# A change to a kernel

A Trainium2 kernel in Tile. Each change is traced through the code before it is run; then its result is given, and at the end why.

## The inputs

From the reference program:

~~~python
kernel_name = 'mk_hybrid_d2_jaxref_r8_e64ec9'
~~~

The reference program's inputs, by name, type and shape:

~~~text
L0_attn_a_hidden_states: float32 [4, 1024, 128]
L0_attn_a_Wq: float32 [128, 128]
L0_attn_a_Wf: float32 [128, 128]
L0_attn_a_Wi: float32 [128, 128]
L0_attn_a_Wo: float32 [128, 128]
L0_attn_b_Wq: float32 [128, 128]
L0_attn_b_Wk: float32 [128, 128]
L0_attn_b_Wv: float32 [128, 1024]
L0_attn_b_Wo: float32 [1024, 128]
L0_ffn_gate_weight: float32 [8, 128]
L0_ffn_ln_gamma: float32 [128]
L0_ffn_ln_beta: float32 [128]
L0_ffn_wi: float32 [8, 128, 512]
L0_ffn_wo: float32 [8, 512, 128]
L0_ffn_conf_w1: float32 [64, 128]
L0_ffn_conf_b1: float32 [64]
L0_ffn_conf_w2: float32 [1, 64]
L0_ffn_conf_b2: float32 [1]
L0_ffn_comp_w: float32 [1, 128]
L0_ffn_comp_b: float32 [1]
L1_attn_a_Wq: float32 [128, 128]
L1_attn_a_bq: float32 [128]
L1_attn_a_Wk: float32 [128, 128]
L1_attn_a_bk: float32 [128]
L1_attn_a_Wv: float32 [128, 128]
L1_attn_a_bv: float32 [128]
L1_attn_a_Wo: float32 [128, 128]
L1_attn_a_bo: float32 [128]
L1_attn_b_W_attn: float32 [128, 384]
L1_attn_b_b_attn: float32 [384]
L1_attn_b_W_proj: float32 [128, 128]
L1_attn_b_b_proj: float32 [128]
L1_attn_b_temperature: float32 [1]
L1_ffn_w1_w: float32 [512, 128]
L1_ffn_w1_s: float32 [512]
L1_ffn_w2_w: float32 [512, 128]
L1_ffn_w2_s: float32 [512]
L1_ffn_h1_w: float32 [512, 512]
L1_ffn_h1_s: float32 [512]
L1_ffn_h2_w: float32 [512, 512]
L1_ffn_h2_s: float32 [512]
L1_ffn_w3_w: float32 [128, 512]
L1_ffn_w3_s: float32 [128]
~~~

## The kernel

This version passes the check below. Parts that the changes do not touch are left out, as marked.

~~~python
import math
from collections import deque
from contextlib import ExitStack, contextmanager
from functools import partial
import numpy as np
import concourse.bass as bass
import concourse.tile as tile
from concourse import mybir
from concourse._compat import with_exitstack
from concourse.masks import make_identity
F32 = mybir.dt.float32
I32 = mybir.dt.int32
# ... lines 13 to 16 left out
P = 128
B, T = 4, 1024
NB = T // P
NT = B * NB
H = 16
DK = P // H
NE, CAP, NI = 8, 256, 512
NSLOT = NE * CAP
NH = 512
NEAR = 2 * NB + 4
EPS = 1e-5
BIG = 1e30
class Core:
    def __init__(self, ctx: ExitStack, tc: tile.TileContext):
        self.tc, self.nc = tc, tc.nc
        nc = tc.nc
        self.const = ctx.enter_context(tc.tile_pool(name="const", bufs=1))
        self.x = self.const.tile([P, NT, P], F32, name="x")
        self.ident = self.const.tile([P, P], F32, name="ident")
        make_identity(nc, self.ident)
        self.ones = self.const.tile([P, P], F32, name="ones")
        nc.gpsimd.memset(self.ones, 1.0)
        self.turn = 0
    @contextmanager
    def psum(self, name, singles, doubles):
        space = bass.MemoryType.PSUM
        with (
            self.tc.tile_pool(name=f"{name}_ps1", bufs=singles, space=space) as self.ps1,
            self.tc.tile_pool(name=f"{name}_ps2", bufs=doubles, space=space) as self.ps2,
        ):
            yield
# ... lines 48 to 57 left out
    def transpose(self, dst, srcs, scale=None):
        for i in range(0, len(srcs), 4):
            part = srcs[i : i + 4]
            ps = self.bank()
            for j, src in enumerate(part):
                self.nc.tensor.transpose(ps[:, j * P : (j + 1) * P], src, self.ident)
            n = len(part) * P
            if scale is None:
                self.evacuate(dst[:, i * P : i * P + n], ps[:, :n])
            else:
                self.nc.scalar.activation(dst[:, i * P : i * P + n], ps[:, :n], AF.Copy, scale=scale)
    def layernorm(self, pool, dst, src, n, scalar=False):
# ... lines 70 to 85 left out
        if scalar:
            nc.vector.scalar_tensor_tensor(c, mv[:, :, 0], -1.0, r, ALU.mult, ALU.mult)
            for t in range(n):
                nc.scalar.activation(
                    dst[:, t, :], src[:, t, :], AF.Identity, bias=c[:, t : t + 1], scale=r[:, t : t + 1]
# ... lines 91 to 96 left out
    def normed(self, pool, b, bufs=2):
        xn = pool.tile([P, NB, P], F32, tag="xn", name="xn", bufs=bufs)
        self.layernorm(pool, xn, self.x[:, b * NB : (b + 1) * NB, :], NB)
        xnT = pool.tile([P, T], F32, tag="xnT", name="xnT")
        self.transpose(xnT, [xn[:, t, :] for t in range(NB)])
        return xnT
    def load(self, pool, name, ap, engine=None):
        t = pool.tile(list(ap.shape), F32, tag=name, name=name)
        (engine or self.nc.sync).dma_start(t, ap)
        return t
    def add_to_x(self, t, ps):
        self.nc.vector.tensor_add(self.x[:, t, :], self.x[:, t, :], ps)
def gated_linear_attention(k: Core, wqf_d, wi_d, wo_rep_d, x_d, prepare, after):
    nc, tc = k.nc, k.tc
    scale = DK ** (-0.5)
    with tc.tile_pool(name="gla_w", bufs=1) as wp, tc.tile_pool(name="gla", bufs=2) as pool:
        for b in range(B):
# ... lines 114 to 117 left out
            if b == 0:
                wqf = k.load(wp, "gla_wqf", wqf_d, nc.scalar)
                wi = k.load(wp, "gla_wi", wi_d, nc.scalar)
                wo_rep = k.load(wp, "gla_wo", wo_rep_d, nc.scalar)
        wi_rep = wp.tile([P, DK, P], F32, name="wi_rep")
        cols = wi.rearrange("p (h j) -> p h j", j=DK)
        for j in range(DK):
            nc.gpsimd.tensor_copy(
                wi_rep[:, j, :].rearrange("p (h c) -> p h c", c=DK),
                cols[:, :, j : j + 1].to_broadcast([P, H, DK]),
            )
        prepare()
        ready = {}
        def front(b):
# ... lines 132 to 134 left out
            xnT = pool.tile([P, T], F32, tag="xnT", name="xnT")
# ... lines 136 to 138 left out
            for t in range(0, NB, 2):
# ... lines 140 to 159 left out
                for g in range(4):
                    nc.scalar.activation(e[:, g, :], e[:, g, :], AF.Copy, scale=ssum[:, g : g + 1])
                yield
            qT = pool.tile([P, T], F32, tag="qT", name="qT")
            k.transpose(qT, [sm[:, t, 0, :] for t in range(NB)], scale)
            aT = pool.tile([P, T], F32, tag="aT", name="aT")
            k.transpose(aT, [sm[:, t, 1, :] for t in range(NB)], 1.0)
            kT = pool.tile([P, T], F32, tag="kT", name="kT")
            nc.scalar.activation(kT, aT, AF.Copy, bias=1.0, scale=-1.0)
            ready[b] = xnT, qT, aT, kT
            yield
        def values(b, j):
            v = k.banks()
            for c in range(2):
                nc.tensor.matmul(
                    v[:, c * 512 : (c + 1) * 512],
                    lhsT=wi_rep[:, j, :],
                    rhs=ready[b][0][:, c * 512 : (c + 1) * 512],
# ... lines 178 to 181 left out
        columns = [(b, j) for b in range(B) for j in range(DK)]
        following = iter(())
        for _ in front(0):
# ... lines 185 to 187 left out
        for n in range(len(columns) + 2):
            if n < len(columns):
                b, j = columns[n]
                _, qT, aT, kT = ready[b]
                v = coming
                u = pool.tile([P, T], F32, tag="u", name="u")
# ... lines 194 to 201 left out
                if j == DK - 1:
# ... lines 203 to 205 left out
                s = pool.tile([P, T], F32, tag="s", name="s", bufs=4)
# ... lines 207 to 209 left out
                for _ in range(3):
                    next(following, None)
            if n >= 2:
# ... lines 213 to 216 left out
                for t in range(NB):
                    cut = slice(t * P, (t + 1) * P)
                    nc.tensor.matmul(
                        out[b][:, cut], lhsT=s[:, cut], rhs=wo_rep[:, j, :], start=(j == 0 and t % 4 == 0),
                        stop=(j == DK - 1), skip_group_check=True,
                    )
                if j == DK - 1:
                    rows = k.x[:, b * NB : (b + 1) * NB, :].rearrange("p t d -> p (t d)")
                    nc.vector.tensor_add(rows, rows, out.pop(b))
                    for _ in following:
                        pass
                    following = after(pool, b)
        for _ in following:
            pass
class Experts:
    def __init__(self, k: Core, pool, dram, gateT_d, gamma_d, beta_d, wi_d, wo_d):
        nc = k.nc
        self.gateT = k.load(pool, "gateT", gateT_d)
        self.gamma = k.load(pool, "gamma", gamma_d)
        self.beta = k.load(pool, "beta", beta_d)
        self.wi_d, self.wo_d = wi_d, wo_d
        self.less = pool.tile([P, NE], F32, name="less")
        nc.gpsimd.iota(
            self.less, [[1, NE]], base=-NE, channel_multiplier=0, allow_small_or_imprecise_dtypes=True
        )
        self.spare = pool.tile([P, NT], F32, name="spare")
        nc.gpsimd.iota(
            self.spare, [[P, NT]], base=NSLOT, channel_multiplier=1, allow_small_or_imprecise_dtypes=True
        )
        self.before = pool.tile([P, P], F32, name="before")
        nc.gpsimd.affine_select(
            out=self.before, in_=k.ones, pattern=[[1, P]], compare_op=ALU.is_ge, fill=0.0,
            base=-1, channel_multiplier=-1,
        )
        self.carry = pool.tile([P, NE, NB], F32, name="carry")
        nc.gpsimd.memset(self.carry, 1.0)
        nc.gpsimd.memset(self.carry[:, :, 0:1], 0.0)
        self.taken = pool.tile([P, NE], F32, name="taken")
        self.weight = pool.tile([P, NT], F32, name="weight")
        self.slot = pool.tile([P, NT], I32, name="slot")
        self.slots = dram.tile([NSLOT + NT * P, P], F32, name="slots")
        self.sent = []
        self.answers = [dram.tile([NSLOT, P], F32, name=f"answers{i}") for i in range(2)]
        zero = pool.tile([P, P], F32, name="zero")
        nc.gpsimd.memset(zero, 0.0)
        for i in range(NSLOT // P):
            nc.scalar.dma_start(self.slots[i * P : (i + 1) * P, :], zero)
    def load(self, k: Core, pool):
        return [
            (
                k.load(pool, f"wi{e}", self.wi_d[e]),
                k.load(pool, f"wo{e}", self.wo_d[e].rearrange("(c p) h -> p c h", p=P)),
            )
            for e in range(NE)
        ]
def dispatch(k: Core, m: Experts, pool, name, b, tags):
# ... lines 273 to 278 left out
    if b == 0:
        nc.vector.memset(m.taken, 0.0)
        m.sent.clear()
# ... lines 282 to 308 left out
    for to, i in ((z, 1), (x, 0)):
        for t in range(NB):
            nc.scalar.activation(
                to[:, t, :], x[:, t, :], AF.Identity, bias=shift[:, i, t : t + 1], scale=r[:, i, t : t + 1]
            )
        yield
    zT = pool.tile([P, T], F32, tag=tags[1], name="zT", bufs=1)
    for i in range(0, NB, 4):
        ps = k.bank()
        for j in range(4):
            nc.tensor.transpose(ps[:, j * P : (j + 1) * P], z[:, i + j, :], k.ident)
        nc.scalar.activation(zT[:, i * P : (i + 4) * P], ps, AF.Identity, bias=m.beta, scale=m.gamma)
# ... lines 321 to 331 left out
    top_b = top.unsqueeze(2).to_broadcast(shape)
    less_b = m.less.unsqueeze(1).to_broadcast(shape)
# ... lines 334 to 338 left out
    nc.vector.tensor_tensor(onehot, less_b, who.unsqueeze(2).to_broadcast(shape), ALU.is_equal)
# ... lines 340 to 343 left out
    ps = k.bank()
# ... lines 345 to 369 left out
    base = tile_of("base")
    nc.vector.tensor_scalar(base, who, float(NE), float(CAP), ALU.add, ALU.mult)
    spare = m.spare[:, cut]
    to = tile_of("to")
    nc.vector.tensor_add(to, base, rank)
    nc.vector.tensor_sub(to, to, spare)
    nc.vector.tensor_mul(to, to, keep)
    nc.vector.tensor_add(to, to, spare)
    to_i = pool.tile([P, NB], I32, tag="d_to_i", name="d_to_i", bufs=2)
    nc.vector.tensor_copy(to_i, to)
    nc.vector.tensor_mul(rank, rank, keep)
    nc.vector.tensor_add(base, base, rank)
    nc.vector.tensor_copy(m.slot[:, cut], base)
    yield
    for t in range(NB):
# ... lines 385 to 390 left out
        k.tc.declare_no_dep(sent.ins, group=f"sent_{name}", reason="rows of their own")
# ... lines 392 to 395 left out
def experts(k: Core, m: Experts, which, weights, pool):
    nc, x = k.nc, k.x
    answers = m.answers[which]
    for e, (wi, wo) in enumerate(weights):
        rows = slice(e * CAP, (e + 1) * CAP)
        given = pool.tile([P, CAP // P, P], F32, tag="given", name="given", bufs=NE)
        load = nc.sync.dma_start(given, m.slots[rows, :].rearrange("(a p) f -> p a f", p=P))
# ... lines 403 to 407 left out
        ps = k.bank()
        for a in range(CAP // P):
            nc.tensor.transpose(ps[:, a * P : (a + 1) * P], given[:, a, :], k.ident)
# ... lines 411 to 424 left out
        for a in range(CAP // P):
            for c in range(NI // P):
                nc.tensor.matmul(
                    ops[:, a * P : (a + 1) * P],
                    lhsT=hid[:, c, a * P : (a + 1) * P],
                    rhs=wo[:, c, :],
# ... lines 431 to 435 left out
        nc.scalar.dma_start(answers[rows, :].rearrange("(a p) f -> p a f", p=P), answer)
# ... lines 437 to 440 left out
            out_offset=None,
            in_=answers,
            in_offset=bass.IndirectOffsetOnAxis(ap=m.slot[:, t : t + 1], axis=0),
        )
        nc.vector.scalar_tensor_tensor(
            x[:, t, :], got, m.weight[:, t : t + 1], x[:, t, :], ALU.mult, ALU.add
        )
class Pairs:
    def __init__(self, k: Core, pool, dram, name, held, near):
        nc = k.nc
        self.k, self.name, self.at, self.held = k, name, near, held
        self.rows = 62
        self.q = [pool.tile([P, T], F32R, name=f"{name}_q{i}") for i in range(held)]
        self.k_ = [pool.tile([P, T], F32R, name=f"{name}_k{i}") for i in range(held)]
        for t in self.q:
# ... lines 456 to 499 stand in the diff
        q = self.q[n % self.held][rows, queries]
        kk = self.k_[n % self.held][rows, keys]
        lhsT, rhs = (q, kk) if stationary == "q" else (kk, q)
        self.k.nc.tensor.matmul(out, lhsT=lhsT, rhs=rhs, start=True, stop=stop, skip_group_check=True)
    def hide(self, ps, g):
        for a in range(2):
            part = self.halves[64 * g : 64 * g + 64, a]
            self.k.nc.tensor.matmul(
                ps, lhsT=part[:, 0, :], rhs=part[:, 1, :], start=False, stop=(a == 1),
                skip_group_check=True,
            )
    def maxima(self, n, pool, steps):
        k, nc = self.k, self.k.nc
        nm = pool.tile([P, 2, 2, NB], F32, tag="nm", name="nm", bufs=3)
        for i, c in steps:
            cols = min(512, (i + 1) * P - 512 * c)
            for g in range(2):
# ... lines 517 to 521 left out
                to = nm[:, c, g, i : i + 1]
                if i < 4 * (c + 1):
                    junk = pool.tile([P, 512], F32, tag="junk", name="junk", bufs=1)
                    nc.vector.tensor_tensor_reduce(
                        junk[:, :cols], ps[:, :cols], self.mask[:, 512 - cols :], -1.0, 3e38,
                        ALU.add, ALU.min, to,
                    )
                else:
                    nc.vector.tensor_reduce(to, ps[:, :cols], AX.X, ALU.max, negate=True)
            yield
        nc.vector.tensor_tensor(nm[:, 0, :, 4:], nm[:, 0, :, 4:], nm[:, 1, :, 4:], ALU.min)
        def finish():
            ps = k.bank()
            nc.tensor.transpose(ps[:16, :P], nm[:, 0].rearrange("p g i -> p (g i)"), k.ident)
# ... lines 536 to 539 left out
            for g in range(2):
                for r, part in enumerate((hi, lo)):
                    at = 64 * g + self.rows + r
                    nc.sync.dma_start(
                        self.q[n % self.held].bitcast(F32)[at : at + 1, :].rearrange("o (i c) -> o i c", c=P),
                        part.bitcast(F32)[g * NB : (g + 1) * NB, :],
# ... lines 546 to 549 left out
def softmax_attention(k: Core, pairs: Pairs, work, ps_e, scale, maxima, prologue, consume, hold, beside):
    nc = k.nc
    per = H // 2
    count = B * per
    def all_maxima():
        finish = None
        for n in range(count):
            pieces = maxima(n)
            next(pieces)
# ... lines 559 to 561 left out
            finish = yield from pieces
# ... lines 563 to 565 left out
    def some(n=1):
        for _ in range(min(n, len(later))):
# ... lines 568 to 570 left out
    for n in range(4):
        pairs.load(n)
    for _ in range(len(BY_QUERY) * 3):
        next(ahead, None)
    late = None
    for first in range(0, count, 2):
        if first % per == 2 and first // per + 1 < B:
            prologue(first // per + 1)
        for n in (first + 4, first + 5):
            if n < count:
                pairs.load(n)
        for c, j in BY_KEY:
# ... lines 583 to 585 left out
            for i in range(2):
                n = first + i
                ps = ps_e.tile([P, 2, 512], F32, tag="scores", name="scores")
                for g in range(2):
                    pairs.product(
# ... lines 591 to 593 left out
                if j >= 4 * c:
                    for g in range(2):
                        pairs.hide(ps[:, g, :P], g)
                tag = "e_first" if hold and j == 0 else "e"
                e = work.tile([P, 2, 512], F32, tag=tag, name=tag)
                nc.scalar.activation(e[:, :, :w], ps[:, :, :w], AF.Exp, scale=scale)
# ... lines 600 to 608 left out
    for part in late:
        later.extend(part() or ())
# ... lines 611 to 614 left out
def causal_attention(k: Core, pairs: Pairs, wq_d, wk_d, wv_d, wo_d, after):
# ... lines 616 to 618 left out
    with (
        tc.tile_pool(name="ca", bufs=1) as one,
        tc.tile_pool(name="ca_s", bufs=2) as two,
        tc.tile_pool(name="ca_e", bufs=4) as work,
        tc.tile_pool(name="ca_ps", bufs=4, space=space) as k.ps1,
        tc.tile_pool(name="ca_pse", bufs=1, space=space) as ps_e,
        tc.tile_pool(name="ca_pso", bufs=1, space=space) as ps_o,
    ):
        wq = k.load(one, "ca_wq", wq_d)
        wk = k.load(one, "ca_wk", wk_d)
        wv = k.load(one, "ca_wv", wv_d)
        wo = k.load(one, "ca_wo", wo_d)
        normal = {}
        def prologue(b):
            xnT = k.normed(two, b, 1)
            normal[b] = xnT
            for which, w in enumerate((wq, wk)):
                hi = two.tile([P, T], F32R, tag="hi", name="hi", bufs=1)
                lo = two.tile([P, T], F32R, tag="lo", name="lo", bufs=1)
# ... lines 638 to 643 left out
                pairs.lay_out(b, which, hi, lo)
# ... lines 645 to 647 left out
        held = {}
        def values(b, r):
            v = two.tile([P, NB, 4, dv], F32, tag="v", name="v")
            held[b, r] = v
            def piece(t):
                ps = k.bank()
                for i in range(2):
                    nc.tensor.matmul(
                        ps[:, i * 256 : (i + 1) * 256],
                        lhsT=normal[b][:, (t + i) * P : (t + i + 1) * P],
                        rhs=wv[:, r * 256 : (r + 1) * 256],
# ... lines 659 to 662 left out
        def project(b, r, c, ctxt):
            acc = held["acc", c]
            ps = k.bank()
            for i in range(2):
                nc.tensor.matmul(ps, lhsT=wo[:, r, i, :], rhs=ctxt[:, i, :], start=(i == 0), stop=(i == 1))
# ... lines 668 to 671 left out
        def add(b, c):
            ps = k.bank()
            for t in range(4):
                cut = slice(t * P, (t + 1) * P)
                nc.tensor.transpose(ps[:, cut], held["acc", c][:, cut], k.ident)
            at = b * NB + 4 * c
            rows = k.x[:, at : at + 4, :].rearrange("p t d -> p (t d)")
            nc.vector.tensor_add(rows, rows, ps)
        beside = deque()
        def follow(b):
            pieces = after(two, b)
            beside.extend([lambda: None, *([lambda: next(pieces, None)] * 12)])
        def consume(b, r, c, j, es):
            skip = max(j - 4 * c, 0) * P
            if j == 0:
                held["o"] = [ps_o.tile([P, 512], F32, tag=f"o{i}", name=f"o{i}") for i in range(2)]
                held["e"] = es
                if r == 0:
                    held["acc", c] = two.tile([P, 512], F32, tag=f"acc{c}", name=f"acc{c}", bufs=1)
            outs, v = held["o"], held[b, r]
            total = held["e"]
# ... lines 693 to 695 left out
            def product(which):
                for i in range(4):
                    nc.tensor.matmul(
                        outs[which][32 * i : 32 * i + 32, skip:],
                        lhsT=v[:, j, i, 32 * which : 32 * which + 32],
                        rhs=es[i // 2][:, i % 2, : 512 - skip],
# ... lines 702 to 707 left out
            def second():
                product(1)
                if j:
                    for i in range(2):
                        to = total[i][:, :, skip:]
                        nc.gpsimd.tensor_add(to, to, es[i][:, :, : 512 - skip])
# ... lines 714 to 728 left out
                def invert(t):
                    part = raw[:, 2, t * P : (t + 1) * P]
                    nc.vector.reciprocal(part, part)
                ctxt = two.tile([P, 2, 512], F32, tag="ctx", name="ctx")
# ... lines 733 to 741 left out
                return todo
            return first, second
        softmax_attention(
            k, pairs, work, ps_e, 1.0 / math.sqrt(DK), partial(pairs.maxima, pool=two, steps=BY_QUERY),
            prologue, consume, True, beside,
        )
def alibi_rows(k: Core, pairs: Pairs, qrows_d, krows_d):
    nc, tc = k.nc, k.tc
    with tc.tile_pool(name="aa_rows", bufs=2) as pool:
        krows = pool.tile([P, T], F32, tag="rows", name="krows")
# ... lines 752 to 774 stand in the diff
        tc.tile_pool(name="aa", bufs=1) as one,
        tc.tile_pool(name="aa_s", bufs=2) as two,
        tc.tile_pool(name="aa_e", bufs=4) as work,
        tc.tile_pool(name="aa_ps", bufs=3, space=space) as k.ps1,
# ... lines 779 to 801 stand in the diff
            for which, (w, bias) in enumerate(((wq, bq), (wk, bk))):
                hi = two.tile([P, T], F32R, tag="hi", name="hi", bufs=1)
                lo = two.tile([P, T], F32R, tag="lo", name="lo", bufs=1)
                for c in range(2):
                    cut = slice(c * 512, (c + 1) * 512)
                    ps = k.bank()
                    nc.tensor.matmul(ps, lhsT=w, rhs=xnT[:, cut], start=True, stop=True)
                    val = two.tile([P, 512], F32, tag="val", name="val")
                    if which == 0:
                        nc.vector.tensor_scalar(val, ps, bias, scale, ALU.add, ALU.mult)
                    else:
                        nc.vector.tensor_scalar(val, ps, bias, None, ALU.add)
                    nc.scalar.copy(hi[:, cut], val)
# ... lines 815 to 820 stand in the diff
                    nc.tensor.matmul(
                        ps[:, i * P : (i + 1) * P], lhsT=xnT[:, (t + i) * P : (t + i + 1) * P], rhs=wv,
                        start=True, stop=True,
                    )
                nc.scalar.copy(
                    v[:, t : t + 4, :, :DK], ps.rearrange("p (t h d) -> p t h d", t=4, d=DK)
                )
        held = {}
        def consume(b, r, c, j, es):
            skip = max(j - 4 * c, 0) * P
            end = j == 4 * c + 3
            if j == 0:
                held["o"] = ps_o.tile([P, 512], F32, tag="o", name="o")
                if r == 0:
                    held["ctx", c] = two.tile([P, 4, H, DK], F32, tag="ctx", name="ctx")
            o, ctxt, v = held["o"], held["ctx", c], vs[b % 2]
            if end:
                o_sb = two.tile([P, 512], F32, tag="o_sb", name="o_sb")
            def second():
                for i in range(4):
                    nc.tensor.matmul(
                        o[32 * i : 32 * i + 32, skip:],
                        lhsT=v[:, j, 4 * r + i, :],
                        rhs=es[i // 2][:, i % 2, : 512 - skip],
# ... lines 845 to 849 left out
                def divide():
                    ps = k.bank()
                    for i in range(4):
                        cut = slice(i * P, (i + 1) * P)
                        nc.tensor.transpose(ps[:, cut], o_sb[:, cut], k.ident)
                    got = ps.rearrange("p (t h d) -> p t h d", t=4, d=32)
                    sums = two.tile([P, 4, 4], F32, tag="sums", name="sums")
                    nc.vector.reciprocal(sums, got[:, :, :, DK])
                    nc.vector.tensor_mul(
                        ctxt[:, :, 4 * r : 4 * r + 4, :],
                        got[:, :, :, :DK],
                        sums.unsqueeze(3).to_broadcast([P, 4, 4, DK]),
# ... lines 862 to 865 left out
                def project():
                    ps = k.bank()
                    for i in range(4):
                        out = ps[:, i * P : (i + 1) * P]
                        nc.tensor.matmul(out, lhsT=cT[:, i * P : (i + 1) * P], rhs=wo, start=True, stop=False)
                        nc.tensor.matmul(out, lhsT=k.ones[0:1, :], rhs=bo, start=False, stop=True)
                    at = b * NB + 4 * c
                    rows = k.x[:, at : at + 4, :].rearrange("p t d -> p (t d)")
                    nc.vector.tensor_add(rows, rows, ps)
# ... lines 875 to 877 left out
        softmax_attention(
            k, pairs, work, ps_e, 1.0, partial(pairs.maxima, pool=two, steps=BY_QUERY), prologue, consume,
            False, deque(),
        )
class Rotary:
    def __init__(self, k: Core, pool, wq_d, bq_d, wqs_d, bqs_d, wkkv_d, bkkv_d, wo_d, bo_d, cosT_d, sinT_d, cos_d, sin_d, block_d):
        self.k = k
        self.wq = k.load(pool, "ra_wq", wq_d)
        self.wqs = k.load(pool, "ra_wqs", wqs_d)
        self.wkkv = k.load(pool, "ra_wkkv", wkkv_d)
        self.bq = k.load(pool, "ra_bq", bq_d)
        self.bqs = k.load(pool, "ra_bqs", bqs_d)
        self.bkkv = k.load(pool, "ra_bkkv", bkkv_d)
        self.wo = k.load(pool, "ra_wo", wo_d)
        self.bo = k.load(pool, "ra_bo", bo_d.partition_broadcast(P))
        self.cosT = k.load(pool, "ra_cosT", cosT_d, k.nc.scalar)
        self.sinT = k.load(pool, "ra_sinT", sinT_d, k.nc.scalar)
        self.cos = k.load(pool, "ra_cos", cos_d, k.nc.scalar)
        self.sin = k.load(pool, "ra_sin", sin_d, k.nc.scalar)
        self.block = k.load(pool, "ra_block", block_d, k.nc.scalar)
    def pieces(self, pool, b):
# ... lines 899 to 904 left out
        nc.gpsimd.tensor_add(x, x, self.bo.to_broadcast([P, NB, P]))
        xnT = pool.tile([P, T], F32, tag="ra_xnT", name="ra_xnT", bufs=1)
        k.transpose(xnT, [xn[:, t, :] for t in range(NB)])
        yield
        qT = pool.tile([P, T], F32, tag="ra_qT", name="ra_qT", bufs=1)
        for c in range(2):
            cut = slice(c * 512, (c + 1) * 512)
            ps = k.banks()
            for i, w in enumerate((self.wq, self.wqs)):
# ... lines 914 to 917 left out
            nc.vector.scalar_tensor_tensor(
                qT[:, cut], ps[:, :512], self.bq, self.cosT[:, cut], ALU.add, ALU.mult
            )
            nc.vector.scalar_tensor_tensor(
                other, ps[:, 512:], self.bqs, self.sinT[:, cut], ALU.add, ALU.mult
            )
            nc.gpsimd.tensor_add(qT[:, cut], qT[:, cut], other)
            yield
        kk = pool.tile([P, NB, P], F32, tag="ra_kk", name="ra_kk", bufs=1)
        v = pool.tile([P, NB, P], F32, tag="ra_v", name="ra_v", bufs=1)
        for t in range(NB):
            ps = k.bank()
            nc.tensor.matmul(
                ps[:, : 3 * P], lhsT=xnT[:, t * P : (t + 1) * P], rhs=self.wkkv, start=True, stop=False
# ... lines 932 to 939 stand in the diff
                yield
        ps = k.bank()
        for t in range(NB):
            nc.tensor.matmul(
                ps[:, :P], lhsT=v[:, t, :], rhs=kk[:, t, :], start=(t == 0), stop=(t == NB - 1)
            )
        vk = pool.tile([P, P], F32, tag="ra_vk", name="ra_vk", bufs=1)
        nc.vector.tensor_mul(vk, ps[:, :P], self.block)
        yield
        ps = k.bank()
        nc.tensor.matmul(ps[:, :P], lhsT=vk, rhs=self.wo, start=True, stop=True)
# ... lines 951 to 953 left out
        for i in range(0, NB, 4):
# ... lines 955 to 960 left out
            rows = x[:, i : i + 4, :].rearrange("p t d -> p (t d)")
            nc.vector.tensor_add(rows, rows, ps)
        yield
class Dense:
    def __init__(self, k: Core, weights_d):
        self.inexact = k.const.tile([1, 1], I32, name="inexact")
        self.weights_d = dict(zip(("w1", "w2", "h1", "h2", "w3"), weights_d))
    def look(self, k: Core, pool):
# ... lines 969 to 973 left out
        for i, part in enumerate(parts):
            n = part.shape[1]
            w = pool.tile([P, 512], F32, tag="ff_look", name="ff_look")
            nc.sync.dma_start(w[:, :n], part)
# ... lines 978 to 986 left out
        ps = k.bank()
        nc.tensor.transpose(ps[:1, :P], each, k.ident)
# ... lines 989 to 993 left out
    def ready(self, k: Core, pool, loads, s1_d, s2_d, t1_d, t2_d, s3_d):
        self.s1 = k.load(pool, "ff_s1", s1_d)
        self.s2 = k.load(pool, "ff_s2", s2_d)
        self.t1 = k.load(pool, "ff_t1", t1_d)
        self.t2 = k.load(pool, "ff_t2", t2_d)
        self.s3 = k.load(pool, "ff_s3", s3_d)
        self.short = {}
        for name, w in self.load(k, loads).items():
            short = pool.tile(list(w.shape), F32R, name=f"ff_{name}s")
            self.short[name] = short
            for c in range(w.shape[1]):
                k.nc.scalar.copy(short[:, c, :], w[:, c, :])
    def load(self, k: Core, pool):
        return {
            name: k.load(pool, f"ff_{name}", ap.rearrange("(c p) o -> p c o", p=P))
            for name, ap in self.weights_d.items()
        }
def dense_layer(k: Core, f: Dense, name, before=None, out_d=None):
    flag = k.nc.values_load(f.inexact[0:1, 0:1], min_val=0, max_val=1)
    with k.tc.If(flag == 0) as whole:
        dense_parts(k, f, name, True, before, out_d)
    with whole.Else():
        dense_parts(k, f, name, False, before, out_d)
def dense_parts(k: Core, f: Dense, name, exact, before, out_d):
# ... lines 1018 to 1021 left out
    with tc.tile_pool(name=f"ff_{name}{n_parts}", bufs=2) as pool, tc.tile_pool(name=f"ff_{name}{n_parts}w", bufs=1) as wp:
        w = f.short if exact else f.load(k, wp)
# ... lines 1024 to 1028 left out
        def norm(b):
# ... lines 1030 to 1033 left out
            to = parts("xnT", [P, T], 1)
            for i in range(0, NB, 4):
                ps = k.bank()
                for j in range(4):
                    nc.tensor.transpose(ps[:, j * P : (j + 1) * P], xn[:, i + j, :], k.ident)
                split([t[:, i * P : (i + 4) * P] for t in to], ps)
            normal[b] = to
            yield
        def split(to, value, pool_does=False):
            if pool_does:
                nc.gpsimd.tensor_copy(to[0], value)
            else:
                nc.scalar.copy(to[0], value)
            if exact:
                (nc.gpsimd if pool_does else nc.vector).tensor_sub(to[1], value, to[0].bitcast(F32))
        def product(ps, weights, inputs):
            steps = [(c, i) for c in range(len(inputs)) for i in range(n_parts)]
            for s, (c, i) in enumerate(steps):
                nc.tensor.matmul(
                    ps, lhsT=weights[:, c, :], rhs=inputs[c][i], start=(s == 0), stop=(s == len(steps) - 1)
                )
        def lot(n):
            b, half = divmod(n, 2)
            following = norm(b + 1) if half and b + 1 < B else iter(())
            if n == 0:
                for _ in norm(0):
# ... lines 1060 to 1062 left out
            for o in range(nc_h):
                ps = k.banks()
                for i, which in enumerate(("w1", "w2")):
                    product(
                        ps[:, i * 512 : (i + 1) * 512],
                        w[which][:, :, o * P : (o + 1) * P],
# ... lines 1069 to 1071 left out
                nc.scalar.activation(gate, ps[:, :512], AF.Silu, scale=f.s1[:, o : o + 1])
                to = gate if exact else h[0][:, o, :]
                nc.vector.scalar_tensor_tensor(
                    to, ps[:, 512:], f.s2[:, o : o + 1], gate, ALU.mult, ALU.mult
# ... lines 1076 to 1080 left out
            for which, s in (("h1", f.t1), ("h2", f.t2)):
                nxt = parts("h", [P, nc_h, 512], 3)
                for o in range(nc_h):
                    ps = k.bank()
                    product(
                        ps, w[which][:, :, o * P : (o + 1) * P],
# ... lines 1087 to 1090 left out
                    nc.scalar.activation(val, ps, AF.Gelu, scale=s[:, o : o + 1])
                    if exact:
                        if o % 2:
                            nc.gpsimd.tensor_copy(hi, val)
                        else:
                            nc.scalar.activation(hi, ps, AF.Gelu, scale=s[:, o : o + 1])
# ... lines 1097 to 1103 left out
            nc.scalar.activation(y, ps, AF.Copy, scale=f.s3)
            yield
            ps = k.bank()
            for t in range(4):
                nc.tensor.transpose(ps[:, t * P : (t + 1) * P], y[:, t * P : (t + 1) * P], k.ident)
            at = b * NB + half * 4
            rows = k.x[:, at : at + 4, :]
            nc.vector.tensor_add(
                rows.rearrange("p t d -> p (t d)"), rows.rearrange("p t d -> p (t d)"), ps
            )
            if out_d is not None:
                nc.sync.dma_start(
                    out_d[b, cut, :].rearrange("(t p) d -> p t d", p=P), rows
# ... lines 1117 to 1122 left out
        for _ in range(16):
            next(ahead, None)
        lots = [lot(n) for n in range(2 * B)]
        for tick in range(5 * B + 2):
            for lane in range(2):
                n, stage = divmod(tick - 2 * lane, 5)
                if 0 <= n < B:
                    next(lots[2 * n + lane])
                next(ahead, None)
@with_exitstack
# ... lines 1133 to 1139 stand in the diff
        f = Dense(k, [a[n] for n in _DENSE])
        def beside_gla(pool, b):
            yield from dispatch(k, m[0], pool, "0", b, ("d_z", "d_zT"))
            if b == 0:
                yield from f.look(k, pool)
        def prepare():
            m.append(
                Experts(k, wp, dram, a["gateT"], a["gamma"], a["beta"], a["moe_wi"], a["moe_wo"])
            )
            weights.append(m[0].load(k, side))
        with k.psum("first", 2, 3):
            gated_linear_attention(
                k, a["gla_wqf"], a["gla_wi"], a["gla_wo"], a["x"], prepare, beside_gla,
            )
        with tc.tile_pool(name="ca_pairs", bufs=1) as rows:
            pairs = Pairs(k, rows, dram, "ca", 6, 1)
            with k.psum("moe0", 4, 2), tc.tile_pool(name="moe0", bufs=2) as pool:
                experts(k, m[0], 0, weights[0], pool)
            first.close()
            causal_attention(
# ... lines 1160 to 1182 stand in the diff
    "ra_wq", "ra_bq", "ra_wqs", "ra_bqs", "ra_wkkv", "ra_bkkv", "ra_wo", "ra_bo",
    "ra_cosT", "ra_sinT", "ra_cos", "ra_sin", "ra_block",
]
_ALIBI = [
    "aa_wq", "aa_wk", "aa_wv", "aa_bq", "aa_bk", "aa_bv", "aa_wo", "aa_bo", "aa_temp",
]
def _split(v):
    v = np.asarray(v, np.float32)
    hi = ((v.view(np.uint32) + np.uint32(0x800)) & np.uint32(0xFFFFF000)).view(np.float32)
    return hi, (v - hi).astype(np.float32)
def _alibi_rows():
    start = 2.0 ** (-(2.0 ** (-(math.log2(H) - 3))))
    slopes = np.float32([start * start**i for i in range(H)])
    tile_of, place = np.divmod(np.arange(T), P)
    q = np.zeros((H, NEAR, T), np.float32)
    kk = np.zeros((NEAR, T), np.float32)
    steps = P * (np.arange(NB)[:, None] - tile_of[None, :])
    q[:, :NB], q[:, NB : 2 * NB] = _split(slopes[:, None, None] * steps.astype(np.float32))
    kk[:NB] = kk[NB : 2 * NB] = tile_of[None, :] == np.arange(NB)[:, None]
    q[:, 2 * NB], q[:, 2 * NB + 1] = (s[:, None] for s in _split(slopes))
    kk[2 * NB : 2 * NB + 2] = place
    q[:, 2 * NB + 2], q[:, 2 * NB + 3] = _split(-slopes[:, None] * place.astype(np.float32))
    kk[2 * NB + 2 :] = 1.0
    return q, kk
def _swapped(w):
    return w.reshape(*w.shape[:-1], -1, 2)[..., ::-1].reshape(w.shape)
def _columns(v):
    return v.reshape(-1, P).T
def _rotary_tables():
    freqs = (1.0 / np.float32(10000.0) ** np.arange(0, DK, 2, dtype=np.float32)).astype(np.float32)
    angles = np.arange(T, dtype=np.float32)[:, None] * freqs[None, :]
    cos = np.repeat(np.cos(angles), 2, axis=1)
    sin = np.repeat(np.sin(angles), 2, axis=1) * np.tile(np.float32([-1.0, 1.0]), DK // 2)
# ... lines 1216 to 1222 stand in the diff
    wo = i["L0_attn_a_Wo"].reshape(H, 1, DK, P)
    qrows, krows = _alibi_rows()
    a = {
        "x": i["L0_attn_a_hidden_states"],
        "gla_wqf": np.concatenate([i["L0_attn_a_Wq"], i["L0_attn_a_Wf"]], axis=1),
        "gla_wi": i["L0_attn_a_Wi"],
        "gla_wo": np.broadcast_to(wo, (H, DK, DK, P)).reshape(P, DK, P),
        "gateT": i["L0_ffn_gate_weight"].T,
        "gamma": i["L0_ffn_ln_gamma"][:, None],
        "beta": i["L0_ffn_ln_beta"][:, None],
# ... lines 1233 to 1235 left out
        "ca_wk": i["L0_attn_b_Wk"],
        "ca_wv": i["L0_attn_b_Wv"],
        "ca_wo": i["L0_attn_b_Wo"].reshape(4, 4, 2, 32, P).transpose(1, 3, 0, 2, 4).reshape(P, 4, 2, P),
        "ra_wq": ra["Wq"],
        "ra_bq": ra["bq"][:, None],
        "ra_wqs": _swapped(ra["Wq"]),
        "ra_bqs": _swapped(ra["bq"])[:, None],
        "ra_wkkv": np.concatenate([ra["Wk"], _swapped(ra["Wk"]), ra["Wv"]], axis=1),
        "ra_bkkv": np.concatenate([ra["bk"], _swapped(ra["bk"]), ra["bv"]])[None, :],
        "ra_wo": ra["Wo"],
# ... lines 1246 to 1253 stand in the diff
        "aa_wv": wa[:, 2 * P :],
        "aa_bq": ba[:P, None],
        "aa_bk": ba[P : 2 * P, None],
        "aa_bv": ba[2 * P :, None],
        "aa_wo": i["L1_attn_b_W_proj"],
        "aa_bo": i["L1_attn_b_b_proj"][None, :],
        "aa_temp": i["L1_attn_b_temperature"],
        "aa_qrows": qrows,
        "aa_krows": krows,
        "ff_w1": i["L1_ffn_w1_w"].T,
        "ff_s1": _columns(i["L1_ffn_w1_s"]),
        "ff_w2": i["L1_ffn_w2_w"].T,
        "ff_s2": _columns(i["L1_ffn_w2_s"]),
        "ff_h1": i["L1_ffn_h1_w"].T,
        "ff_t1": _columns(i["L1_ffn_h1_s"]),
        "ff_h2": i["L1_ffn_h2_w"].T,
        "ff_t2": _columns(i["L1_ffn_h2_s"]),
        "ff_w3": i["L1_ffn_w3_w"].T,
# ... lines 1272 to 1274 left out
def kernel(**inputs):
# ... lines 1276 to 1285 left out
    out = nc.dram_tensor("out_0_dram", (B, T, P), F32, kind="ExternalOutput").ap()
# ... lines 1287 to 1290 left out
~~~

## The check

Each version is built for the chip and then run in the instruction-level simulator with its race detector on. The run must end, and the outputs must be finite and agree with the reference within bounds. A version can fail by a data race, a semaphore race, a deadlock, NaN or inf, wrong values, a read of memory that it has not written, or a refusal by the build. The simulator fills memory that was never written with NaN and refuses most reads of bytes that still belong to an earlier tile. Tile gives a tile its slot at its first write; tiles of one tag take their slots in the order in which the code first writes them, while other ready work may be reordered; a deadlock over slots is found when the kernel is built.

## Change 1, to the kernel above

~~~diff
--- before.py
+++ after.py
@@ -456,44 +456,45 @@
             nc.gpsimd.memset(t.bitcast(F32), 0.0)
         for t in self.k_:
             nc.gpsimd.memset(t.bitcast(F32), 1.0)
-        full = pool.tile([P, 2, P], F32, name="full")
-        nc.gpsimd.memset(full, 0.0)
-        nc.gpsimd.tensor_copy(full[:, 0, :], k.ident)
-        nc.gpsimd.affine_select(
-            out=full[:, 1, :], in_=full[:, 1, :], pattern=[[1, P]], compare_op=ALU.is_ge,
-            fill=-BIG, base=0, channel_multiplier=-1,
-        )
+        self.halves = pool.tile([P, 2, 2, P], F32R, name="halves")
+        with k.tc.tile_pool(name=f"{name}_set", bufs=1) as tmp:
+            full = tmp.tile([P, 2, P], F32, name="full")
+            nc.gpsimd.memset(full, 0.0)
+            nc.gpsimd.tensor_copy(full[:, 0, :], k.ident)
+            nc.gpsimd.affine_select(
+                out=full[:, 1, :], in_=full[:, 1, :], pattern=[[1, P]], compare_op=ALU.is_ge,
+                fill=-BIG, base=0, channel_multiplier=-1,
+            )
+            low = tmp.tile([P, 2, P], F32R, name="low")
+            nc.gpsimd.tensor_copy(low, full)
+            for g in range(2):
+                for a in range(2):
+                    nc.scalar.dma_start(
+                        self.halves.bitcast(F32)[64 * g : 64 * g + 64, a, :, :],
+                        low.bitcast(F32)[64 * a : 64 * a + 64, :, :],
+                    )
         self.mask = pool.tile([P, 512], F32, name="mask")
         nc.gpsimd.memset(self.mask, 0.0)
         nc.gpsimd.affine_select(
             out=self.mask, in_=self.mask, pattern=[[-1, 512]], compare_op=ALU.is_ge, fill=-BIG,
             base=512 - P, channel_multiplier=1,
         )
-        low = pool.tile([P, 2, P], F32R, name="low")
-        nc.gpsimd.tensor_copy(low, full)
-        self.halves = pool.tile([P, 2, 2, P], F32R, name="halves")
-        for g in range(2):
-            for a in range(2):
-                nc.scalar.dma_start(
-                    self.halves.bitcast(F32)[64 * g : 64 * g + 64, a, :, :],
-                    low.bitcast(F32)[64 * a : 64 * a + 64, :, :],
-                )
         self.images = [
-            [dram.tile([H, DK, 4, T], F32, name=f"{name}_{s}{i}") for s in "qk"] for i in range(2)
+            [dram.tile([H, near + 4 * DK, T], F32, name=f"{name}_{s}{i}") for s in "qk"] for i in range(2)
         ]
     def lay_out(self, b, which, hi, lo):
-        rows = self.images[b % 2][which].rearrange("h d a t -> (h d) a t")
+        rows = self.images[b % 2][which][:, self.at :, :].rearrange("h (d a) t -> h d a t", a=4)
         for a in range(4):
             part = (lo if a >= 2 else hi) if which == 0 else (lo if a % 2 else hi)
-            self.k.nc.sync.dma_start(rows[:, a, :], part.bitcast(F32))
+            self.k.nc.sync.dma_start(rows[:, :, a, :], part.bitcast(F32))
     def load(self, n):
         b, p = divmod(n, H // 2)
         for which, tiles in ((0, self.q), (1, self.k_)):
+            skip = self.at if which else 0
             for g in range(2):
-                at = 64 * g + self.at
                 self.k.nc.sync.dma_start(
-                    tiles[n % self.held].bitcast(F32)[at : at + 4 * DK, :],
-                    self.images[b % 2][which][2 * p + g].rearrange("d a t -> (d a) t"),
+                    tiles[n % self.held].bitcast(F32)[64 * g + skip : 64 * g + self.at + 4 * DK, :],
+                    self.images[b % 2][which][2 * p + g, skip:, :],
                 )
     def product(self, out, n, g, queries, keys, stationary, last, stop=True):
         rows = slice(64 * g, 64 * g + self.rows + 2 * last)
@@ -752,23 +753,32 @@
         nc.scalar.dma_start(krows[:NEAR, :], krows_d)
         krows_r = pool.tile([P, T], F32R, tag="rows_r", name="krows_r")
         nc.gpsimd.tensor_copy(krows_r[:NEAR, :], krows[:NEAR, :])
-        for h in range(H):
-            at = 64 * (h % 2)
-            nc.sync.dma_start(
-                pairs.k_[h // 2].bitcast(F32)[at : at + NEAR, :], krows_r.bitcast(F32)[:NEAR, :]
-            )
+        for i, t in enumerate(pairs.k_):
+            for g in range(2):
+                (nc.sync if g else nc.scalar).dma_start(
+                    t.bitcast(F32)[64 * g : 64 * g + NEAR, :], krows_r.bitcast(F32)[:NEAR, :]
+                )
         for h in range(0, H, 4):
             qrows = pool.tile([P, T], F32, tag="rows", name="qrows")
             nc.scalar.dma_start(qrows[: 4 * NEAR, :], qrows_d[h : h + 4].rearrange("h r t -> (h r) t"))
             qrows_r = pool.tile([P, T], F32R, tag="rows_r", name="qrows_r")
             nc.gpsimd.tensor_copy(qrows_r[: 4 * NEAR, :], qrows[: 4 * NEAR, :])
-            for i in range(4):
-                at = 64 * (i % 2)
+            for i in range(2):
                 nc.sync.dma_start(
-                    pairs.q[(h + i) // 2].bitcast(F32)[at : at + NEAR, :],
-                    qrows_r.bitcast(F32)[i * NEAR : (i + 1) * NEAR, :],
+                    pairs.images[i][0][h : h + 4, :NEAR, :], qrows_r.bitcast(F32)[: 4 * NEAR, :]
                 )
-def alibi_attention(k: Core, pairs: Pairs, wq_d, wk_d, wv_d, bq_d, bk_d, bv_d, wo_d, bo_d, temp_d):
+class AlibiWeights:
+    def __init__(self, k: Core, pool, wq_d, wk_d, wv_d, bq_d, bk_d, bv_d, wo_d, bo_d, temp_d):
+        self.wq = k.load(pool, "aa_wq", wq_d)
+        self.wk = k.load(pool, "aa_wk", wk_d)
+        self.wv = k.load(pool, "aa_wv", wv_d)
+        self.bq = k.load(pool, "aa_bq", bq_d)
+        self.bk = k.load(pool, "aa_bk", bk_d)
+        self.bv = k.load(pool, "aa_bv", bv_d)
+        self.wo = k.load(pool, "aa_wo", wo_d)
+        self.bo = k.load(pool, "aa_bo", bo_d)
+        self.scale = k.load(pool, "aa_scale", temp_d.partition_broadcast(P))
+def alibi_attention(k: Core, pairs: Pairs, weights: AlibiWeights):
     nc, tc = k.nc, k.tc
     space = bass.MemoryType.PSUM
     with (
@@ -779,23 +789,16 @@
         tc.tile_pool(name="aa_pse", bufs=2, space=space) as ps_e,
         tc.tile_pool(name="aa_pso", bufs=1, space=space) as ps_o,
     ):
-        wq = k.load(one, "aa_wq", wq_d)
-        wk = k.load(one, "aa_wk", wk_d)
-        wv = k.load(one, "aa_wv", wv_d)
-        bq = k.load(one, "aa_bq", bq_d)
-        bk = k.load(one, "aa_bk", bk_d)
-        bv = k.load(one, "aa_bv", bv_d)
-        wo = k.load(one, "aa_wo", wo_d)
-        bo = k.load(one, "aa_bo", bo_d)
-        scale = k.load(one, "aa_scale", temp_d.partition_broadcast(P))
+        wq, wk, wv, wo = weights.wq, weights.wk, weights.wv, weights.wo
+        bq, bk, bv, bo, scale = weights.bq, weights.bk, weights.bv, weights.bo, weights.scale
         nc.vector.reciprocal(scale, scale)
         nc.vector.tensor_scalar_mul(scale, scale, 1.0 / math.sqrt(DK))
         ps = k.bank()
         nc.tensor.matmul(ps[:1, :P], lhsT=bv, rhs=wo, start=True, stop=True)
         nc.vector.tensor_add(bo, bo, ps[:1, :P])
         vs = [one.tile([P, NB, H, 32], F32, name=f"v{i}") for i in range(2)]
-        for v in vs:
-            nc.gpsimd.memset(v, 0.0)
+        def clear(v):
+            nc.gpsimd.memset(v[:, :, :, DK:], 0.0)
             nc.gpsimd.memset(v[:, :, :, DK : DK + 1], 1.0)
         def prologue(b):
             xnT = k.normed(two, b, 1)
@@ -815,6 +818,8 @@
                     nc.gpsimd.tensor_sub(lo[:, cut], val, hi[:, cut].bitcast(F32))
                 pairs.lay_out(b, which, hi, lo)
             v = vs[b % 2]
+            if b < 2:
+                clear(v)
             for t in range(0, NB, 4):
                 ps = k.bank()
                 for i in range(4):
@@ -932,8 +937,12 @@
             )
             nc.tensor.matmul(ps[:, : 3 * P], lhsT=k.ones[0:1, :], rhs=self.bkkv, start=False, stop=True)
             ks = pool.tile([P, P], F32, tag="ra_ks", name="ra_ks", bufs=2)
-            nc.vector.tensor_mul(kk[:, t, :], ps[:, :P], self.cos[:, t, :])
-            nc.vector.tensor_mul(ks, ps[:, P : 2 * P], self.sin[:, t, :])
+            for to, at, table in ((kk[:, t, :], 0, self.cos), (ks, P, self.sin)):
+                nc.vector.tensor_mul(
+                    to.rearrange("p (h d) -> p h d", d=DK),
+                    ps[:, at : at + P].rearrange("p (h d) -> p h d", d=DK),
+                    table[:, t, :].unsqueeze(1).to_broadcast([P, H, DK]),
+                )
             nc.scalar.copy(v[:, t, :], ps[:, 2 * P : 3 * P])
             nc.gpsimd.tensor_add(kk[:, t, :], kk[:, t, :], ks)
             if t % 4 == 3:
@@ -1133,7 +1142,8 @@
 def kernel_body(ctx: ExitStack, tc: tile.TileContext, a: dict, out: bass.AP):
     k = Core(ctx, tc)
     dram = ctx.enter_context(tc.tile_pool(name="dram", bufs=1, space=bass.MemoryType.DRAM))
-    with tc.tile_pool(name="moe_w", bufs=1) as wp:
+    wp = ctx.enter_context(tc.tile_pool(name="moe_w", bufs=1))
+    if True:
         m, weights = [], []
         first = ExitStack()
         side = first.enter_context(tc.tile_pool(name="moe0_w", bufs=1, side="right"))
@@ -1160,23 +1170,24 @@
                 k, pairs, a["ca_wq"], a["ca_wk"], a["ca_wv"], a["ca_wo"],
                 lambda pool, b: dispatch(k, m[0], pool, "1", b, ("d_z", "d_zT")),
             )
+        rows = ctx.enter_context(tc.tile_pool(name="aa_pairs", bufs=1))
+        pairs = Pairs(k, rows, dram, "aa", 6, NEAR)
+        alibi_rows(k, pairs, a["aa_qrows"], a["aa_krows"])
+        weights = AlibiWeights(k, rows, *(a[n] for n in _ALIBI))
         with (
             k.psum("moe1", 4, 2), tc.tile_pool(name="moe1", bufs=2) as pool,
-            tc.tile_pool(name="moe1_w", bufs=1) as weights,
+            tc.tile_pool(name="moe1_w", bufs=1) as side,
         ):
-            experts(k, m[0], 1, m[0].load(k, weights), pool)
-    with tc.tile_pool(name="ff_w", bufs=1) as wp:
-        with tc.tile_pool(name="ff_load", bufs=1) as loads:
-            f.ready(k, wp, loads, *(a[n] for n in _SCALES))
-        with k.psum("third", 4, 2), tc.tile_pool(name="ra", bufs=1) as pool:
-            rotary = Rotary(k, pool, *(a[n] for n in _ROTARY))
-            dense_layer(k, f, "0", rotary.pieces)
-        with tc.tile_pool(name="aa_pairs", bufs=1) as rows:
-            pairs = Pairs(k, rows, dram, "aa", H // 2, NEAR)
-            alibi_rows(k, pairs, a["aa_qrows"], a["aa_krows"])
-            alibi_attention(k, pairs, *(a[n] for n in _ALIBI))
-        with k.psum("fourth", 4, 2):
-            dense_layer(k, f, "1", None, out)
+            experts(k, m[0], 1, m[0].load(k, side), pool)
+        with tc.tile_pool(name="ff_w", bufs=1) as wp:
+            with tc.tile_pool(name="ff_load", bufs=1) as loads:
+                f.ready(k, wp, loads, *(a[n] for n in _SCALES))
+            with k.psum("third", 4, 2), tc.tile_pool(name="ra", bufs=1) as pool:
+                rotary = Rotary(k, pool, *(a[n] for n in _ROTARY))
+                dense_layer(k, f, "0", rotary.pieces)
+            alibi_attention(k, pairs, weights)
+            with k.psum("fourth", 4, 2):
+                dense_layer(k, f, "1", None, out)
 _DENSE = ["ff_w1", "ff_w2", "ff_h1", "ff_h2", "ff_w3"]
 _SCALES = ["ff_s1", "ff_s2", "ff_t1", "ff_t2", "ff_s3"]
 _ROTARY = [
@@ -1216,7 +1227,7 @@
     return np.tile(cos, (1, H)).astype(np.float32), np.tile(sin, (1, H)).astype(np.float32)
 def _layout(i):
     cos, sin = _rotary_tables()
-    by_tile = lambda t: t.reshape(NB, P, P).transpose(1, 0, 2)
+    by_tile = lambda t: t.reshape(NB, P, -1).transpose(1, 0, 2)
     block = np.kron(np.eye(H), np.ones((DK, DK))) / math.sqrt(DK)
     wa, ba = i["L1_attn_b_W_attn"], i["L1_attn_b_b_attn"]
     ra = {n: i[f"L1_attn_a_{n}"] for n in ("Wq", "bq", "Wk", "bk", "Wv", "bv", "Wo", "bo")}
@@ -1246,8 +1257,8 @@
         "ra_bo": ra["bo"][None, :],
         "ra_cosT": cos.T,
         "ra_sinT": sin.T,
-        "ra_cos": by_tile(cos),
-        "ra_sin": by_tile(sin),
+        "ra_cos": by_tile(cos[:, :DK]),
+        "ra_sin": by_tile(sin[:, :DK]),
         "ra_block": block.astype(np.float32),
         "aa_wq": wa[:, :P],
         "aa_wk": wa[:, P : 2 * P],
~~~

### Trace

1. The diff, hunk by hunk.
   - `Pairs.__init__`: `full` and `low` move to a temporary pool `{name}_set`, and `halves` is allocated earlier. The DRAM `images` change from `[H, DK, 4, T]` to `[H, near + 4 * DK, T]`.
   - `lay_out`: writes image rows from `self.at` on. `load`: for q it copies from row 0, for k from row `self.at`.
   - `alibi_rows`: fills every `k_` tile in both halves, and q rows now go to `images[i][0][h : h + 4, :NEAR, :]`.
   - `AlibiWeights`: loads move out of `alibi_attention`.
   - `clear(v)`: the memsets of `vs` move into the prologue for b < 2.
   - Rotary: `cos`/`sin` tables shrink to DK columns and are broadcast over heads.
   - `kernel_body`: `moe_w` and `aa_pairs` live in `ctx`, `aa` holds 6 tiles instead of 8, and alibi rows and weights are prepared before `experts` 1.
   - `_layout`: `by_tile` uses -1, and `cos[:, :DK]`.

2. Temporary pool. `low` is read by four scalar-queue DMAs into `halves`: for g=0,1 and a=0,1, partitions 64a..64a+63 go to 64g..64g+63. All 128 partitions of `halves[:, a]` are covered. Could `mask` or later tiles reuse the space of `low` while the DMAs run? Tile's release of `low` depends on all its accessors, so a later tenant waits. Closed by the release.

3. Row order in the image. Old: `"h d a t -> (h d) a t"`, then `"d a t -> (d a) t"`, so row d*4+a. New: `"h (d a) t -> h d a t", a=4` over rows from `at`, so row at+d*4+a. With DK = 8, the slice has 32 rows, d = 0..7. `rows[:, :, a, :]` is [16, 8, 1024], against a source [128, 1024]. Does a differing rank get refused? The existing transfer in `finish` sends `[8, 128]` rows into `"o (i c) -> o i c"`, that is [1, 8, 128], so equal element counts with a differing leading split already occur. It is a weaker witness than a 16 by 8 split of partitions, but no printed line rejects it. The DRAM side has free strides, and the SBUF side keeps partitions in dim 0, as the Trainium skill requires.

4. `load` for aa, near = 20. q: destination rows 64g..64g+51 (52 rows), source `[2p+g, 0:, :]`, 52 rows. Image rows 0..19 are written by `alibi_rows`: h = 0, 4, 8, 12, and for each i = 0, 1, 80 partitions to 4 by 20 rows. That covers 16 heads in both images. Rows 20..51 come from `lay_out`. k: skip = 20, rows 64g+20..64g+51; its first 20 rows were set by `alibi_rows` for all six tiles and both g. Rows 62, 63 remain for the maxima. Every byte has a writer.

5. `load` for ca, constructed as `Pairs(k, rows, dram, "ca", 6, 1)`, so near = at = 1. The image is `[16, 33, 1024]`. q: skip = `self.at if which else 0` = 0, destination rows 64g..64g+32, source `self.images[b % 2][which][2 * p + g, 0:, :]`, 33 rows. Who writes image row 0 of each head? `lay_out` writes `[:, self.at :, :]`, rows 1..32 only. `alibi_rows` is called only with the aa pairs. `__init__` only allocates the DRAM tiles. Could an unprinted line write it? Those lines are unchanged, and before the change no such row existed in the image: all 32 rows per head were data.

6. Earlier, q row 0 was filled by `nc.gpsimd.memset(t.bitcast(F32), 0.0)` and `load` started at `64 * g + self.at`, leaving that zero in place. For n = 0: now row 0 and row 64 of `q[0]` are overwritten by image row 0 of heads 0 and 1. The same happens for n = 1, 2, 3 before the loop, for a middle trip n = 16 and for n = 31. No load escapes it.

7. Is row 0 consumed? `rows = slice(64 * g, 64 * g + self.rows + 2 * last)` starts at 64g and takes 62 or 64 rows, with `self.rows = 62`. k's row 0 keeps 1.0, since k loads from row 1. So each score would gain the unwritten value times 1.0. With memory filled with NaN, every score, maximum and exponential of causal attention follows it. The first offending access is the sync-queue DMA of `load(0)`, reading 4096 bytes of DRAM per half that nothing wrote.

8. Alibi slots: held 6, loads run ahead to first+5 while first, first+1 are in use. Trip first = 0 uses 0,1 and loads 4,5; first = 2 loads 6,7 into slots 0,1, for which Tile tracks the earlier matmuls. The causal pairs use the same depth. No overwrite follows.

9. `clear(v)`: `memset` of columns DK..31, then column DK to 1.0, and the PSUM copy fills `:DK`. b = 0 and 1 cover both `vs`; b = 2, 3 reuse the constants. All columns of `v` have a writer.

10. Rotary: `cos` is a tile of the same 8 columns over 16 heads, so `table[:, t, :].unsqueeze(1).to_broadcast([P, H, DK])` reproduces it. The transposed tables keep full width. VectorE takes one PSUM operand and one SBUF operand, which the Trainium skill permits. Values are unchanged.

11. `kernel_body`: the name `weights` becomes an `AlibiWeights` only after `weights[0]` was used by `experts` 0, and `prepare` has run by then. Six q and six k tiles of 4 KiB take 48 KiB per partition across the moe1, ff and rotary phases. Those phases cannot be totalled from the printed lines, so a space refusal stays an unproved possibility.

12. Ranking: step 5 is certain on every schedule, since no ordering supplies a writer for the ca image's row 0. NaN would be its consequence, but the read of unwritten DRAM comes first. The forecast is a read of never-written memory in the causal pairs' first `load`, with NaN the nearest alternative description.

Verdict before the run: it reads memory that it has not written, or goes out of bounds (chance of passing: 6 in 100).

### Result

The version produced NaN or inf.

~~~text
NonfiniteError: ca_q0_2009 has 1024 nan elements, 3.0303030303030303%
~~~

## Trying a fix

Step 5 found this fault: `ca_q0` is the causal q image, and its 1024 NaN elements are one row of `T`. One row of the 33-row source is 3.0303%. A repair must leave no row that a load copies unwritten; only the alibi pairs fill their reserved q rows.

~~~diff
--- before.py
+++ after.py
@@ -1163,5 +1163,5 @@
             )
         with tc.tile_pool(name="ca_pairs", bufs=1) as rows:
-            pairs = Pairs(k, rows, dram, "ca", 6, 1)
+            pairs = Pairs(k, rows, dram, "ca", 6, 0)
             with k.psum("moe0", 4, 2), tc.tile_pool(name="moe0", bufs=2) as pool:
                 experts(k, m[0], 0, weights[0], pool)
~~~

With `near` at 0 the causal image has 32 rows per head, and `lay_out` writes them all. Partition 64g now carries data for both q and k; row 32 keeps q's 0.0 and k's 1.0, so scores keep their terms. The maxima stay at rows 62 and 63. The build already accepted the space and slots. The remaining risk is a left-out line that relies on the row offset, or a fault in the alibi phase that the early stop hid; both seem less likely than a pass. Chance of passing: 83 in 100.

The patched version passed the check.

The run confirms, in simulation and not on a chip, that the patched version gives finite outputs within bounds. The patch cures the fault: the causal image has no row left without a writer, while the alibi images keep their 20 leading rows. It moves the causal pairs' leading spare row to row 32, which still adds 0.0 * 1.0 to each score, and gives up no part of the change. The space and slot plans held too.

## Why change 1 failed

The rule comes from the check's own terms: memory that was never written holds NaN, so each row that a load copies needs a writer. Before the change the image had 32 data rows per head and the load started at `64 * g + self.at`, which left the zero of `memset` in place.

On a chip (not run) the row holds unknown bytes. With k row 0 at 1.0, a moderate finite value adds the same amount to every score of a query and its maximum, which softmax cancels; NaN or a huge value would not cancel.

The trace in hindsight. The cause was reached. Step 5 decided it, by asking who writes row 0 of the causal image; step 6 added that the load destroys the tile's zero. Both hold. Step 12 and the verdict missed the kind of failure: they ranked a read of never-written memory above NaN, while the check reported NaN or inf, which step 12 had put second. Step 7's spread of NaN to the scores was not shown by the failing run. Its message names `ca_q0`, a name that the code gives to both the q image and a q tile; one row in 33 fits the copy from the one to the other. The patched version settles step 3's doubt over the `[16, 8, 1024]` view and step 11's over space: both survive unchanged there. Step 5 leaned on unprinted lines writing nothing to row 0, which the message bears out.

To carry over. When a buffer gains leading rows for one user of a shared class and a load is widened to copy them, check for every other user that something writes those rows, and what the load now overwrites in the destination.
